# A change to a kernel

A Trainium2 kernel in raw Bass. Each change is traced through the code before it is run; then its result is given, and at the end why.

## The inputs

From the reference program:

~~~python
kernel_name = 'mk_seq_postln_d1_jaxref_r4_17ef04'
~~~

The reference program's inputs, by name, type and shape:

~~~text
L0_attn_x: float32 [32, 512, 256]
L0_attn_Wk: float32 [256, 256]
L0_attn_Wv: float32 [256, 256]
L0_attn_Wr: float32 [256, 256]
L0_attn_Wo: float32 [256, 256]
L0_attn_spatial_decay: float32 [256]
L0_attn_spatial_first: float32 [256]
L0_attn_mix_k: float32 [256]
L0_attn_mix_v: float32 [256]
L0_attn_mix_r: float32 [256]
L0_ffn_attention_mask: float32 [4, 1, 1024, 1024]
L0_ffn_position_ids: int32 [4, 1024]
L0_ffn_router_w: float32 [256, 1]
L0_ffn_router_b: float32 [1]
L0_ffn_wq: float32 [256, 256]
L0_ffn_wk: float32 [256, 256]
L0_ffn_wv: float32 [256, 256]
L0_ffn_wo: float32 [256, 256]
L0_ffn_w1: float32 [256, 1024]
L0_ffn_w2: float32 [1024, 256]
L0_ffn_ln1: float32 [256]
L0_ffn_ln2: float32 [256]
~~~

## The kernel

This version passes the check below. Parts that the changes do not touch are left out, as marked.

~~~python
import concourse.bass as bass
from concourse import mybir
from contextlib import ExitStack
import numpy as np
def rwkv_then_selected_block_kernel(nc, x_tok, x_chan, w_attn, columns, mask_rows, positions,
                                    router_w, router_b, w_qk, w_v, w_o, w_up, w_down,
                                    rho_dram, idx_dram, out):
    fp32 = mybir.dt.float32
    i32 = mybir.dt.int32
    u32 = mybir.dt.uint32
    ALU = mybir.AluOpType
    ACT = mybir.ActivationFunctionType
    AX = mybir.AxisListType
    P = 128
    B, T, C = x_tok.shape
    CC = C // P
    TJ = T // P
    HALF = C // 4
    EPS = 1e-5
    DEN_EXP = 32
    LN2 = 0.6931471805599453
    K = T // 8
    KC = K - 1
    NP = B // 2
    H, HD = 16, 16
    F = w_up.shape[1]
    FC = F // P
    GP = 2
    NG = NP // GP
    MB = mask_rows.shape[0] // 2 // 1024
    TWO_PI_INV = 0.15915494309189535
    C1, C2, C3 = 6.28125, 0.0019340515136718750, 1.2556659146474e-06
    PI = 3.1415925
    HALF_PI = 1.5707963267948966
    MAGIC = 12582912.0
    NEG = -3.0e38
    ctx = ExitStack()
    with ctx:
        def sb(name, shape, dt=fp32):
            return ctx.enter_context(nc.sbuf_tensor(name, shape, dt))
        def sem(name):
            return ctx.enter_context(nc.semaphore(name))
        wa = sb("wa", [P, 4, CC, C])
        wqk = sb("wqk", [P, CC, 2 * C])
        wv = sb("wv", [P, CC, C])
        wo = sb("wo", [P, CC, C])
        wup = sb("wup", [P, CC, F])
        wdn = sb("wdn", [P, FC, C])
        ident = sb("ident", [P, P])
        cols = sb("cols", [P, 4 * CC + 3])
        uw = cols[:, 0:2 * CC].rearrange("p (a c) -> p a c", c=CC)
        gains = cols[:, 2 * CC:4 * CC].rearrange("p (a c) -> p a c", c=CC)
# ... lines 53 to 64 left out
        ARENA = 34000
        arena = sb("arena", [P, ARENA])
        top = [0]
        def place(*shape):
            n = 1
            for s in shape:
                n *= s
            a = arena[:, top[0]:top[0] + n]
            top[0] += n
            assert top[0] <= ARENA, top[0]
            if len(shape) == 2:
                a = a.rearrange("p (a b) -> p a b", b=shape[1])
            elif len(shape) == 3:
                a = a.rearrange("p (a b c) -> p a b c", b=shape[1], c=shape[2])
            return a
        def both(*shape):
            return [place(*shape), place(*shape)]
        xs = [place(T) for _ in range(4)]
# ... lines 83 to 100 left out
        ps = ctx.enter_context(nc.psum_tensor("ps", [P, 8, 512], fp32))
# ... lines 102 to 130 left out
        xsel = place(NP, C)
        x1 = place(NP, C)
# ... lines 133 to 140 left out
        hn = both(C)
        hnT = both(CC, P)
        rq = both(2 * C)
        rtmp = place(2 * C)
        qT = both(CC, P)
        kblk = [place(CC, 2 * P) for _ in range(2)]
        vblk = [place(2, H // 2 * 34) for _ in range(2)]
        sc = place(H, K)
        mx = both(H)
        pr = both(H, K)
        pT = both(TJ, 2 * P)
        rd = both(H)
        osb = both(C)
        oT = both(CC, P)
# ... lines 155 to 241 left out
        hnT_done = sem("hnT_done")
        qk_ready = sem("qk_ready")
        v_ready2 = sem("v_ready2")
        rope_done = sem("rope_done")
        vblk_done = sem("vblk_done")
        qk_turned = sem("qk_turned")
        qT_done = sem("qT_done")
        kblk_done = sem("kblk_done")
        scores_ready = sem("scores_ready")
        s_done = sem("s_done")
        mx_done = sem("mx_done")
        sub_done = sem("sub_done")
        exp_done = sem("exp_done")
        p_turned = sem("p_turned")
        pT_done = sem("pT_done")
        pv_ready = sem("pv_ready")
        rd_done = sem("rd_done")
        o_done = sem("o_done")
        o_turned = sem("o_turned")
        oT_done = sem("oT_done")
        wo_ready = sem("wo_ready")
        x1_done = sem("x1_done")
# ... lines 264 to 287 left out
        def rstd_of(tile, at):
            return tile[:, at.n:at.n + 1] if isinstance(at.n, int) else tile[:, bass.ts(at.n, 1)]
        def pair_at(g, i):
            return slice(GP * g.n + i, GP * g.n + i + 1) if isinstance(g.n, int) else bass.ds(g.n * GP + i, 1)
        def first_part_over(eng):
            for par in range(2):
                eng.wait_ge(row_out[par], 16 * (B // 2))
        block = ctx.enter_context(nc.Block())
        RING = 4
        DEPTH = 3
        def periods(eng, period):
            for k in range(RING):
                period(At(0, k))
            with eng.Fori(1, B // RING) as i:
                for k in range(RING):
                    period(At(i, k))
            for k in range(DEPTH):
                period(At(B // RING, k))
        class At:
            def __init__(self, i, k, ring=RING):
                self.i, self.k, self.ring = i + k // ring, k % ring, ring
                self.n = self.i * ring + self.k
                self.par, self.turn = self.k % 2, self.i * (ring // 2) + self.k // 2
            def back(self, d):
                return At(self.i, self.k - d, self.ring)
            def exists(self):
                return not isinstance(self.n, int) or 0 <= self.n < B
            def below(self, count):
                return not isinstance(self.n, int) or self.n < count
            def had(self, d):
                return not isinstance(self.n, int) or self.n >= d
        def pairs(eng, period):
            for k in range(RING):
                period(At(0, k))
            with eng.Fori(1, NP // RING) as i:
                for k in range(RING):
                    period(At(i, k))
            period(At(NP // RING, 0))
        def by_twos(eng, count, step):
            for k in range(2):
                step(At(0, k, 2))
            with eng.Fori(1, count // 2 - 1) as i:
                for k in range(2):
                    step(At(i, k, 2))
            for k in range(2):
                step(At(count // 2 - 1, k, 2))
        def plain(eng, step):
            for k in range(RING):
                step(At(0, k))
            with eng.Fori(1, NP // RING) as i:
                for k in range(RING):
                    step(At(i, k))
        @block.sync
        def _(sp):
# ... lines 342 to 344 left out
            def load_channels(s):
                if s.had(RING):
                    sp.wait_ge(r_ready, s.n - (RING - 1))
                else:
                    sp.wait_ge(edges_zero, 2 * RING)
                sp.dma_start(xs[s.k][0:HALF, 1:T], x_chan[s.n, 0:HALF, 0:T - 1]).then_inc(chan_in[s.k], 16)
                sp.dma_start(xs[s.k][HALF:P, 0:T - 1], x_chan[s.n, HALF:P, 1:T]).then_inc(chan_in[s.k], 16)
                sp.dma_start(xc[s.k][:, :, :], chan_v[s.n]).then_inc(chan_in[s.k], 16)
            def load_tokens(s):
                if s.had(2):
                    sp.wait_ge(row_out[s.par], 16 * s.turn)
                sp.dma_start(xt[s.par][:, :, :], tok_v[s.n]).then_inc(tok_in[s.par], 16)
            def period(at):
                if at.back(-2).exists():
                    load_channels(at.back(-2))
                if at.had(1):
                    load_tokens(at.back(1))
# ... lines 362 to 366 left out
            for dst, src in ((wqk, w_qk), (wv, w_v), (wo, w_o), (wup, w_up), (wdn, w_down)):
                sp.dma_start(dst[:, :, :], src.rearrange("(c p) o -> p c o", p=P)).then_inc(w2_in, 16)
            with sp.Fori(1, B // RING - 1) as i:
                for k in range(RING):
# ... lines 371 to 385 left out
        def _(pool):
            g = nc.gpsimd
            g.memset(ident[:, :], 0.0).then_inc(ident_made, 1)
            pool.wait_ge(ident_made, 1)
            g.affine_select(out=ident[:, :], in_=ident[:, :], compare_op=ALU.not_equal, fill=1.0,
# ... lines 391 to 396 left out
            for d in range(HD // 2):
                g.memset(inv[:, d:d + 1], float(1.0 / np.float32(10000.0) ** np.float32(2.0 * d / HD))).then_inc(inv_made, 1)
            g.memset(blk[:, :], 0.25).then_inc(blk_made, 1)
            pool.wait_ge(blk_made, 1)
            g.affine_select(out=blk[:, :], in_=blk[:, :], compare_op=ALU.is_ge, fill=0.0, base=0,
                            pattern=[[-HD, P // HD]], channel_multiplier=1).then_inc(blk_made, 1)
            pool.wait_ge(blk_made, 2)
            g.affine_select(out=blk[:, :], in_=blk[:, :], compare_op=ALU.is_ge, fill=0.0, base=HD - 1,
# ... lines 405 to 407 left out
            def wait_apart(semaphore, value):
                pool.wait_ge(semaphore, value)
                if not isinstance(value, int):
                    g.tensor_tensor(tick[:, :], mhalf[:, 0:1], phalf[:, 0:1], ALU.add)
            def differences_of(s):
                pool.wait_ge(chan_in[s.k], 48 * (s.i + 1))
                if s.had(2):
                    pool.wait_ge(r_ready, s.n - 1)
                g.tensor_tensor(diff[:, :], xc[s.k][:, 0, :], xs[s.k][:, :], ALU.subtract).then_inc(diff_made, 1)
                wait_apart(diff_made, s.n + 1)
                for m in range(3):
                    last = g.tensor_scalar(xm[s.par][:, m, :], diff[:, :], mix[:, m:m + 1], 0.0, ALU.mult, ALU.add)
                last.then_inc(scaled, 1)
            def mixes_of(s):
                pool.wait_ge(scaled, s.n + 1)
                for m in range(3):
                    last = g.tensor_tensor(xm[s.par][:, m, :], xm[s.par][:, m, :], xs[s.k][:, :], ALU.add)
                last.then_inc(mixed, 1)
            def log_sum_of(s):
                pool.wait_ge(ls_done, s.n + 1)
                g.tensor_tensor(ld[s.par][:, :, :], ld[s.par][:, :, :], er[s.par][:, :, :], ALU.add).then_inc(sum_done, 1)
            def scale_of(s):
                pool.wait_ge(t2_done, s.n + 1)
                if s.had(2):
                    pool.wait_ge(rows_done, s.n - 1)
                g.tensor_tensor(s2[s.par][:, :], t2[s.par][:, :], mhalf[:, 0:TJ], ALU.pow).then_inc(s2_done, 1)
            differences_of(At(0, 0))
            mixes_of(At(0, 0))
            def period(at):
                nxt = at.back(-1)
                if nxt.exists():
                    differences_of(nxt)
                if nxt.exists():
                    mixes_of(nxt)
                if at.had(3) and at.back(3).exists():
                    scale_of(at.back(3))
                if at.had(1) and at.back(1).exists():
                    log_sum_of(at.back(1))
# ... lines 446 to 452 left out
            def store_group(n):
                pool.wait_ge(outr_done, n + 1)
                for q in range(GP * n, GP * (n + 1)):
                    g.indirect_dma_start(out_rows, bass.IndirectOffsetOnAxis(ap=row_i[:, q:q + 1], axis=0),
                                         outr[:, q, :], None).then_inc(scattered, 16)
# ... lines 458 to 483 left out
        def _(pe):
            mm = nc.tensor.matmul
            def projections(s):
                pe.wait_ge(mixed, s.n + 1)
                for m, ps, ready, used in ((0, psK, k_ready, ek_done), (1, psV, v_ready, ekv_done), (2, psR, r_ready, er_done)):
                    if s.had(1):
                        pe.wait_ge(used, s.n)
                    for o in range(CC):
                        for c in range(CC):
                            rhs = xm[s.par][:, m, :] if c == 0 else xc[s.k][:, c, :]
                            last = mm(ps[:, o, :], wa[:, m, c, o * P:(o + 1) * P], rhs, start=(c == 0), stop=(c == CC - 1))
                    last.then_inc(ready, 1)
            def outputs(s):
                pe.wait_ge(g_ready, s.n + 1)
                if s.had(1):
                    pe.wait_ge(y_added, s.n)
                for j in range(TJ):
                    for c in range(CC):
                        last = mm(psY[:, j, :], gg[s.par][:, c, j * P:(j + 1) * P], wa[:, 3, c, :], start=(c == 0), stop=(c == CC - 1))
                last.then_inc(y_ready, 1)
            def period(at):
                if at.exists():
                    projections(at)
                if at.had(2) and at.back(2).exists():
                    outputs(at.back(2))
# ... lines 509 to 522 left out
            def mask_turn(at):
                pe.wait_ge(mrow_in[at.k], 16 * (at.i + 1))
                if at.had(2):
                    pe.wait_ge(mt_copied, at.n - 1)
                for c in range(TJ):
                    last = nc.tensor.transpose(ps[:, at.par, c * P:(c + 1) * P], mrow[at.k][:, c * P:(c + 1) * P], ident[:, :])
                last.then_inc(mt_turned, 1)
            def mask_pick(at):
                pe.wait_ge(mt_copied, at.n + 1)
                pe.wait_ge(oh_made, at.n + 1)
                if at.had(2):
                    pe.wait_ge(mall_done, at.n - 1)
                for b in range(2):
                    for c in range(TJ):
                        last = mm(ps[b * K:(b + 1) * K, 2 + at.par, 0:K], mrt[at.par][:, c, b * K:(b + 1) * K],
                                  oh[at.par][:, c, b * K:(b + 1) * K], start=(c == 0), stop=(c == TJ - 1))
                last.then_inc(mm_done, 1)
            mask_turn(At(0, 0))
            def mask_period(at):
                if at.back(-1).below(NP):
                    mask_turn(at.back(-1))
                mask_pick(at)
# ... lines 545 to 548 left out
                    mask_period(At(i, k))
            for k in range(RING):
                mask_period(At(NP // RING - 1, k))
            def hn_turn(at):
                pe.wait_ge(hn_made, at.n + 1)
                if at.had(1):
                    pe.wait_ge(hnT_done, at.n)
                for c in range(CC):
                    last = nc.tensor.transpose(ps[:, 6, c * P:(c + 1) * P], hn[at.par][:, c * P:(c + 1) * P], ident[:, :])
                last.then_inc(hn_turned, 1)
            def scores(at):
                pe.wait_ge(qT_done, at.n + 1)
                pe.wait_ge(kblk_done, at.n + 1)
                if at.had(1):
                    pe.wait_ge(s_done, at.n)
                for b in range(2):
                    for c in range(CC):
                        for t in range(4):
                            rows = slice(32 * t, 32 * t + 32)
                            keys = kblk[at.par][rows, c, :].rearrange("p (h k) -> p h k", h=2)
                            last = mm(ps[b * K:(b + 1) * K, t, c * P:(c + 1) * P].rearrange("p (h k) -> p h k", h=2),
                                      qT[at.par][rows, c, b * K:(b + 1) * K], keys[:, :, b * K:(b + 1) * K], start=True, stop=True)
                last.then_inc(scores_ready, 1)
            def projections2(at):
                pe.wait_ge(hnT_done, at.n + 1)
                if at.had(2):
                    pe.wait_ge(x1_done, at.n - 1)
                for c in range(CC):
                    last = mm(ps[:, 7, :], hnT[at.par][:, c, :], wqk[:, c, :], start=(c == 0), stop=(c == CC - 1))
                last.then_inc(qk_ready, 1)
                if at.had(2):
                    pe.wait_ge(o_done, at.n - 1)
                for c in range(CC):
                    last = mm(ps[:, 4, 0:C], hnT[at.par][:, c, :], wv[:, c, :], start=(c == 0), stop=(c == CC - 1))
                last.then_inc(v_ready2, 1)
            def p_turn(at):
                pe.wait_ge(exp_done, at.n + 1)
                if at.had(1):
                    pe.wait_ge(pT_done, at.n)
                for t in range(4):
                    for c in range(CC):
                        last = nc.tensor.transpose(ps[:, t, 256 + c * P:256 + (c + 1) * P],
                                                   pr[at.par].rearrange("p h k -> p (h k)")[:, (t * CC + c) * P:(t * CC + c + 1) * P], ident[:, :])
                last.then_inc(p_turned, 1)
            def qk_turn(at):
                pe.wait_ge(rope_done, at.n + 1)
                if at.had(1):
                    pe.wait_ge(qT_done, at.n)
                    pe.wait_ge(kblk_done, at.n)
                for c in range(4):
                    last = nc.tensor.transpose(ps[:, 5, c * P:(c + 1) * P], rq[at.par][:, c * P:(c + 1) * P], ident[:, :])
                last.then_inc(qk_turned, 1)
            def values(at, before):
                pe.wait_ge(pT_done, at.n + 1)
                pe.wait_ge(vblk_done, before)
                for b in range(2):
                    for hp in range(H // 2):
                        t, c = hp % 4, hp // 4
                        last = mm(ps[b * K:(b + 1) * K, 4, hp * 34:(hp + 1) * 34], pT[at.par][:, t, c * P + b * K:c * P + (b + 1) * K],
                                  vblk[at.par][:, b, hp * 34:(hp + 1) * 34], start=True, stop=True)
                last.then_inc(pv_ready, 1)
            def o_turn(at):
                pe.wait_ge(o_done, at.n + 1)
                if at.had(1):
                    pe.wait_ge(oT_done, at.n)
                for c in range(CC):
                    last = nc.tensor.transpose(ps[:, 6, 256 + c * P:256 + (c + 1) * P], osb[at.par][:, c * P:(c + 1) * P], ident[:, :])
                last.then_inc(o_turned, 1)
            def o_project(at):
                pe.wait_ge(oT_done, at.n + 1)
                for c in range(CC):
                    last = mm(ps[:, 7, 0:C], oT[at.par][:, c, :], wo[:, c, :], start=(c == 0), stop=(c == CC - 1))
                last.then_inc(wo_ready, 1)
            def att_period(at):
                new, old = at.below(NP), at.had(1)
                if new:
                    hn_turn(at)
                if old:
                    scores(at.back(1))
                if new:
                    projections2(at)
                if old:
                    p_turn(at.back(1))
                if new:
                    qk_turn(at)
                if old:
                    values(at.back(1), at.n + 1 if new else at.n)
                    o_turn(at.back(1))
                    o_project(at.back(1))
            pe.wait_ge(w2_in, 5 * 16)
            pairs(pe, att_period)
            def hn2_turn(at):
                pe.wait_ge(hn2_made, at.n + 1)
                if at.had(2):
                    pe.wait_ge(h2T_done, at.n - 1)
                for c in range(CC):
                    last = nc.tensor.transpose(ps[:, 6 + at.par, c * P:(c + 1) * P], hn2[at.par][:, c * P:(c + 1) * P], ident[:, :])
                last.then_inc(hn2_turned, 1)
            plain(pe, hn2_turn)
            def up(g):
                pe.wait_ge(h2T_done, GP * (g.n + 1))
                for k in range(FC // 2):
                    if g.had(1):
                        pe.wait_ge(gelu_done, FC // 2 * (g.n - 1) + k + 1)
                    for h in range(2):
                        f = 2 * k + h
                        for c in range(CC):
                            last = mm(ps[:, k, h * GP * P:(h + 1) * GP * P], wup[:, c, f * P:(f + 1) * P],
                                      h2T[:, c, bass.ts(g.n, GP * P)], start=(c == 0), stop=(c == CC - 1))
                    last.then_inc(up_ready, 1)
            def down(g):
                pe.wait_ge(gelu_done, FC // 2 * (g.n + 1))
                if g.had(2):
                    pe.wait_ge(x2_read, g.n - 1)
                for i in range(GP):
                    for f in range(FC):
                        last = mm(ps[:, 4 + g.par, i * C:(i + 1) * C], uT[g.par][:, f, i * P:(i + 1) * P], wdn[:, f, :],
                                  start=(f == 0), stop=(f == FC - 1))
                last.then_inc(dn_ready, 1)
            def mlp_period(g):
                if g.back(-1).below(NG):
                    up(g.back(-1))
                down(g)
# ... lines 672 to 674 left out
        def _(act):
            a = nc.scalar
            a.preload_act_table_set("natural_log_exp_and_others")
            act.wait_ge(small_in, 3 * 16)
            a.activation(euw[:, :, :], uw, ACT.Exp, scale=1.0 / T).then_inc(eu_made, 1)
            act.wait_ge(consts_made, 4)
            def exp_k_of(s):
                act.wait_ge(k_ready, s.n + 1)
                if s.had(2):
                    act.wait_ge(den_done, s.n - 1)
                a.activation(ek[s.par][:, :, :], psK[:, :, :], ACT.Exp).then_inc(ek_done, 1)
            def exp_r_of(s):
                act.wait_ge(r_ready, s.n + 1)
                if s.had(2):
                    act.wait_ge(sum_done, s.n - 1)
                a.activation(er[s.par][:, :, :], psR[:, :, :], ACT.Exp, scale=-1.0).then_inc(er_done, 1)
            def ln_den_of(s):
                act.wait_ge(den_done, s.n + 1)
                if s.had(2):
                    act.wait_ge(g_ready, s.n - 1)
                a.activation(ld[s.par][:, :, :], bb[s.par][:, :, :], ACT.Ln, scale=2.0 ** -DEN_EXP).then_inc(ld_done, 1)
            def ln_gate_of(s):
                act.wait_ge(clamp_done, s.n + 1)
                a.activation(er[s.par][:, :, :], er[s.par][:, :, :], ACT.Ln, bias=1.0).then_inc(ls_done, 1)
            def reciprocal_of(s):
                act.wait_ge(sum_done, s.n + 1)
                a.activation(ld[s.par][:, :, :], ld[s.par][:, :, :], ACT.Exp, scale=-1.0, bias=lnbias[:, 0:1]).then_inc(rec_done, 1)
            def rows_of(s):
                act.wait_ge(nm_done, s.n + 1)
                for j in range(TJ):
                    last = a.activation(xt[s.par][:, j, :], xt[s.par][:, j, :], ACT.Identity,
                                        scale=s2[s.par][:, j:j + 1], bias=nm[s.par][:, j:j + 1])
                last.then_inc(rows_done, 1)
                act.wait_ge(rows_done, s.n + 1)
                act.dma_start(out_v[s.n], xt[s.par][:, :, :]).then_inc(row_out[s.par], 16)
            def period(at):
                if at.exists():
                    exp_k_of(at)
                if at.had(1) and at.back(1).exists():
                    reciprocal_of(at.back(1))
                if at.exists():
                    exp_r_of(at)
                    ln_den_of(at)
                    ln_gate_of(at)
                if at.had(3) and at.back(3).exists():
                    rows_of(at.back(3))
# ... lines 721 to 726 left out
            act.wait_ge(ssq_done, 1)
            a.activation(rstd[:, :], ssq[:, :], ACT.Ln, scale=1.0 / C, bias=lnbias[:, 1:2]).then_inc(rstd_done, 1)
            act.wait_ge(rstd_done, 1)
            a.activation(rstd[:, :], rstd[:, :], ACT.Exp, scale=-0.5).then_inc(rstd_done, 1)
            def mask_copy(at):
                act.wait_ge(mt_turned, at.n + 1)
                if at.had(2):
                    act.wait_ge(mm_done, at.n - 1)
                a.activation(mrt[at.par].rearrange("p c k -> p (c k)"), ps[:, at.par, :], ACT.Copy).then_inc(mt_copied, 1)
            plain(act, mask_copy)
            def hnT_copy(at):
                act.wait_ge(hn_turned, at.n + 1)
                if at.had(2):
                    act.wait_ge(v_ready2, at.n - 1)
                for c in range(CC):
                    last = a.activation(hnT[at.par][:, c, :], ps[:, 6, c * P:(c + 1) * P], ACT.Copy, scale=gains[:, 0, c:c + 1])
                last.then_inc(hnT_done, 1)
            def v_copy(at):
                act.wait_ge(v_ready2, at.n + 1)
                if at.had(2):
                    act.wait_ge(pv_ready, at.n - 1)
                for b in range(2):
                    for h in range(2):
                        dst = vblk[at.par][h * K:(h + 1) * K, b, :].rearrange("p (n d) -> p n d", d=34)[:, :, h * HD:(h + 1) * HD]
                        src = ps[b * K:(b + 1) * K, 4, 0:C].rearrange("p (n d) -> p n d", d=2 * HD)[:, :, h * HD:(h + 1) * HD]
                        last = a.activation(dst, src, ACT.Copy)
                last.then_inc(vblk_done, 1)
            def exp_p(at):
                act.wait_ge(sub_done, at.n + 1)
                if at.had(2):
                    act.wait_ge(p_turned, at.n - 1)
                a.activation(pr[at.par][:, :, 0:KC], sc[:, :, 0:KC], ACT.Exp).then_inc(exp_done, 1)
            def q_copy(at):
                act.wait_ge(qk_turned, at.n + 1)
                if at.had(2):
                    act.wait_ge(scores_ready, at.n - 1)
                a.activation(qT[at.par].rearrange("p c k -> p (c k)"), ps[:, 5, 0:CC * P], ACT.Copy).then_inc(qT_done, 1)
            def k_copy(at):
                for h in range(2):
                    last = a.activation(kblk[at.par][:, :, h * P:(h + 1) * P], ps[:, 5, CC * P:2 * CC * P].rearrange("p (c k) -> p c k", c=CC),
                                        ACT.Copy, scale=bm[:, h:h + 1])
                last.then_inc(kblk_done, 1)
            def pT_copy(at):
                act.wait_ge(p_turned, at.n + 1)
                if at.had(2):
                    act.wait_ge(pv_ready, at.n - 1)
                a.activation(pT[at.par], ps[:, 0:4, 256:512], ACT.Copy).then_inc(pT_done, 1)
            def oT_copy(at):
                act.wait_ge(o_turned, at.n + 1)
                if at.had(2):
                    act.wait_ge(wo_ready, at.n - 1)
                a.activation(oT[at.par].rearrange("p c k -> p (c k)"), ps[:, 6, 256:512], ACT.Copy).then_inc(oT_done, 1)
            def att_period(at):
                new, old = at.below(NP), at.had(1)
                if new:
                    hnT_copy(at)
                    v_copy(at)
                if old:
                    exp_p(at.back(1))
                if new:
                    q_copy(at)
                    k_copy(at)
                if old:
                    pT_copy(at.back(1))
                    oT_copy(at.back(1))
            act.wait_ge(bm_made, 1)
            act.wait_ge(zero_made, 1)
            pairs(act, att_period)
            act.wait_ge(ssq2_done, 1)
            a.activation(rstd2[:, :], ssq[:, :], ACT.Ln, scale=1.0 / C, bias=lnbias[:, 1:2]).then_inc(rstd2_done, 1)
            act.wait_ge(rstd2_done, 1)
            a.activation(rstd2[:, :], rstd2[:, :], ACT.Exp, scale=-0.5).then_inc(rstd2_done, 1)
            a.preload_act_table(ACT.Gelu_apprx_tanh)
            def h2T_copy(at):
                act.wait_ge(hn2_turned, at.n + 1)
                for c in range(CC):
                    last = a.activation(h2T[:, c, bass.ts(at.n, P)], ps[:, 6 + at.par, c * P:(c + 1) * P], ACT.Copy, scale=gains[:, 1, c:c + 1])
                last.then_inc(h2T_done, 1)
            plain(act, h2T_copy)
            def gelu_of(g):
                if g.had(2):
                    act.wait_ge(dn_ready, g.n - 1)
                for k in range(FC // 2):
                    act.wait_ge(up_ready, FC // 2 * g.n + k + 1)
                    a.activation(uT[g.par][:, 2 * k:2 * k + 2, :].rearrange("p f n -> p (f n)"), ps[:, k, :], ACT.Gelu_apprx_tanh).then_inc(gelu_done, 1)
            by_twos(act, NG, gelu_of)
        @block.vector
        def _(dve):
# ... lines 815 to 854 left out
            def clamp_of(s):
                dve.wait_ge(er_done, s.n + 1)
                v.tensor_scalar(er[s.par][:, :, :], er[s.par][:, :, :], 2.0 ** 62, None, ALU.min).then_inc(clamp_done, 1)
            def gate_of(s):
                par = s.par
                dve.wait_ge(rec_done, s.n + 1)
                if s.had(2):
                    dve.wait_ge(y_ready, s.n - 1)
                dve.wait_ge(num_done, s.n + 1)
                for c in range(CC):
                    last = v.tensor_tensor(gg[par][:, c, :].rearrange("p (j q) -> p q j", j=TJ),
                                           aa[par][:, c, :].rearrange("p (q j) -> p q j", j=TJ),
                                           ld[par][:, c, :].rearrange("p (q j) -> p q j", j=TJ), ALU.mult)
                last.then_inc(g_ready, 1)
# ... lines 869 to 888 left out
            def shift_of(s):
                dve.wait_ge(s2_done, s.n + 1)
                v.scalar_tensor_tensor(nm[s.par][:, :], stat[s.par][:, :, 0], -1.0, s2[s.par][:, :], ALU.mult, ALU.mult).then_inc(nm_done, 1)
            def period(at):
                if at.exists():
                    recurrence_of(at)
                if at.exists():
                    clamp_of(at)
                if at.had(1) and at.back(1).exists():
                    gate_of(at.back(1))
                if at.had(3) and at.back(3).exists():
                    shift_of(at.back(3))
                if at.had(2) and at.back(2).exists():
                    statistics_of(at.back(2))
            periods(dve, period)
            n_chain = [0]
            def link(ins):
                n_chain[0] += 1
                ins.then_inc(dve_chain, 1)
                dve.wait_ge(dve_chain, n_chain[0])
# ... lines 909 to 915 left out
            link(v.tensor_tensor(by_j, stats_all[:, :, :, 2], tok[0], ALU.mult))
            v.tensor_scalar(tokall[:, 3, :], tokall[:, 3, :], rbb[:, 0:1], None, ALU.add).then_inc(w_ready, 1)
            dve.wait_ge(root_out, 1)
            v.tensor_tensor(tok[2], tok[0], tok[1], ALU.mult).then_inc(rho_ready, 1)
# ... lines 920 to 947 left out
            link(v.tensor_copy(posf[:, :], posg[:, :]))
            dve.wait_ge(inv_made, HD // 2)
            HF = HD // 2
            link(v.tensor_tensor(ang[:, :].rearrange("p (n d) -> p n d", d=HF), posf[:, :].unsqueeze(2).to_broadcast([P, NP, HF]),
# ... lines 952 to 967 left out
            def one_hot(at):
                if at.had(2):
                    dve.wait_ge(mm_done, at.n - 1)
                v.tensor_tensor(oh[at.par], ib[:, at.n, :].unsqueeze(1).to_broadcast([P, TJ, P]),
                                tcol[:, :].unsqueeze(2).to_broadcast([P, TJ, P]), ALU.is_equal).then_inc(oh_made, 1)
            def mask_keep(at):
                dve.wait_ge(mm_done, at.n + 1)
                v.tensor_copy(mall[:, at.n, :], ps[:, 2 + at.par, 0:K]).then_inc(mall_done, 1)
            def mask_period(at):
                if at.back(-1).below(NP):
                    one_hot(at.back(-1))
                mask_keep(at)
# ... lines 980 to 988 left out
            dve.wait_ge(rstd_done, 2)
            dve.wait_ge(mall_done, NP)
            dve.wait_ge(sin_done, 1)
            for par in range(2):
                link(v.memset(vblk[par], 0.0))
                for h in range(2):
                    link(v.memset(vblk[par][h * K:(h + 1) * K, :, :].rearrange("p b (n d) -> p (b n) d", d=34)[:, :, 32 + h:33 + h], 1.0))
                link(v.memset(pr[par][:, :, KC:K], 0.0))
            v.memset(rd[0], 0.0).then_inc(zero_made, 1)
            def normed(at):
                if at.had(2):
                    dve.wait_ge(hn_turned, at.n - 1)
                v.tensor_scalar(hn[at.par], xsel[:, at.n, :], rstd_of(rstd, at), None, ALU.mult).then_inc(hn_made, 1)
            def softmax_in(at):
                dve.wait_ge(scores_ready, at.n + 1)
                if at.had(1):
                    dve.wait_ge(exp_done, at.n)
                mask = mall[:, at.n, :].unsqueeze(1).unsqueeze(1).to_broadcast([P, 4, 4, K])
                v.tensor_tensor(sc.rearrange("p (t h) k -> p t h k", t=4), ps[:, 0:4, 0:256].rearrange("p t (h k) -> p t h k", k=K),
                                mask, ALU.add).then_inc(s_done, 1)
                dve.wait_ge(s_done, at.n + 1)
                v.tensor_reduce(mx[at.par], sc[:, :, 0:KC], AX.X, ALU.max).then_inc(mx_done, 1)
                dve.wait_ge(mx_done, at.n + 1)
                v.tensor_tensor(sc[:, :, 0:KC], sc[:, :, 0:KC], mx[at.par].unsqueeze(2).to_broadcast([P, H, KC]),
                                ALU.subtract).then_inc(sub_done, 1)
            def rope(at):
                dve.wait_ge(qk_ready, at.n + 1)
                if at.had(2):
                    dve.wait_ge(qk_turned, at.n - 1)
                src = ps[:, 7, :].rearrange("p (h a d) -> p h a d", a=2, d=HF)
                dst = rq[at.par].rearrange("p (h a d) -> p h a d", a=2, d=HF)
                tmp = rtmp.rearrange("p (h a d) -> p h a d", a=2, d=HF)
                cos = trg[:, 0, at.n, :].unsqueeze(1)
                sin = trg[:, 1, at.n, :].unsqueeze(1)
                v.tensor_tensor(dst, src, cos.unsqueeze(1).to_broadcast([P, 2 * H, 2, HF]), ALU.mult)
                for half in range(2):
                    last = v.tensor_tensor(tmp[:, :, half, :], src[:, :, 1 - half, :], sin.to_broadcast([P, 2 * H, HF]), ALU.mult)
                last.then_inc(rope_part, 1)
                dve.wait_ge(rope_part, at.n + 1)
                for half, op in ((0, ALU.subtract), (1, ALU.add)):
                    last = v.tensor_tensor(dst[:, :, half, :], dst[:, :, half, :], tmp[:, :, half, :], op)
                last.then_inc(rope_done, 1)
            def output_of(at):
                dve.wait_ge(pv_ready, at.n + 1)
                o = ps[:, 4, 0:H // 2 * 34].rearrange("p (n d) -> p n d", d=34)
                v.reciprocal(rd[at.par].rearrange("p (n h) -> p n h", h=2), o[:, :, 32:34]).then_inc(rd_done, 1)
                dve.wait_ge(rd_done, at.n + 1)
                if at.had(2):
                    dve.wait_ge(o_turned, at.n - 1)
                v.tensor_tensor(osb[at.par].rearrange("p (n h d) -> p n h d", h=2, d=HD), o[:, :, 0:32].rearrange("p n (h d) -> p n h d", h=2),
                                rd[at.par].rearrange("p (n h) -> p n h", h=2).unsqueeze(3).to_broadcast([P, H // 2, 2, HD]),
                                ALU.mult).then_inc(o_done, 1)
            def residual(at):
                dve.wait_ge(wo_ready, at.n + 1)
                v.tensor_tensor(x1[:, at.n, :], ps[:, 7, 0:C], xsel[:, at.n, :], ALU.add).then_inc(x1_done, 1)
            def att_period(at):
                new, old = at.below(NP), at.had(1)
                if old:
                    softmax_in(at.back(1))
                if new:
                    rope(at)
                if at.back(-1).below(NP):
                    normed(at.back(-1))
                if old:
                    output_of(at.back(1))
                    residual(at.back(1))
            normed(At(0, 0))
            for k in range(RING):
                att_period(At(0, k))
            with dve.Fori(1, NP // RING - 1) as i:
                for k in range(RING):
                    att_period(At(i, k))
            for k in range(RING + 1):
                att_period(At(NP // RING - 1, k))
            dve.wait_ge(x1_done, NP)
            link(v.tensor_tensor(sq2, x1, x1, ALU.mult))
            v.tensor_tensor(xshare, xsel, sel[:, 3, :].unsqueeze(2).to_broadcast([P, NP, C]), ALU.mult)
            v.reduce_sum(ssq[:, :], sq2, AX.X).then_inc(ssq2_done, 1)
            dve.wait_ge(rstd2_done, 2)
            def normed2(at):
                if at.had(2):
                    dve.wait_ge(hn2_turned, at.n - 1)
                v.tensor_scalar(hn2[at.par], x1[:, at.n, :], rstd_of(rstd2, at), None, ALU.mult).then_inc(hn2_made, 1)
            plain(dve, normed2)
            def finish(g):
                x2g, f, pair0 = x2[g.par], fst[:, g.par, :, :], bass.ts(g.n, GP)
                dve.wait_ge(dn_ready, g.n + 1)
                v.tensor_tensor(x2g, ps[:, 4 + g.par, :].rearrange("p (i c) -> p i c", c=C), x1[:, pair0, :], ALU.add).then_inc(x2_read, 1)
                dve.wait_ge(x2_read, g.n + 1)
                v.tensor_tensor(x2g, x2g, sel[:, 2, pair0].unsqueeze(2).to_broadcast([P, GP, C]), ALU.mult).then_inc(x2_weighted, 1)
                dve.wait_ge(x2_weighted, g.n + 1)
                v.tensor_tensor(x2g, x2g, xshare[:, pair0, :], ALU.add).then_inc(x2_done, 1)
                dve.wait_ge(x2_done, g.n + 1)
                for i in range(GP):
# ... lines 1083 to 1089 left out
                dve.wait_ge(fag_done, g.n + 1)
                v.tensor_scalar(f[:, :, 8], f[:, :, 7], EPS, None, ALU.add).then_inc(fvar_done, 1)
                dve.wait_ge(fpow_done, g.n + 1)
                for i in range(GP):
# ... lines 1094 to 1097 left out
def kernel(**inputs):
# ... lines 1099 to 1122 left out
    aps = [nc.dram_tensor(n, a.shape, mb.dt.from_np(a.dtype), kind="ExternalInput").ap() for n, a in arrays.items()]
    rho = nc.dram_tensor("rho_scratch", (x.shape[0] * x.shape[1], 1), mb.dt.float32).ap()
    idx = nc.dram_tensor("idx_scratch", (32, 64), mb.dt.float32).ap()
    out = nc.dram_tensor("out", x.shape, mb.dt.float32, kind="ExternalOutput").ap()
# ... lines 1127 to 1129 left out
~~~

## The check

Each version is built for the chip and then run in the instruction-level simulator with its race detector on. The run must end, and the outputs must be finite and agree with the reference within bounds. A version can fail by a data race, a semaphore race, a deadlock, NaN or inf, wrong values, a read of memory that it has not written, or a refusal by the build. The simulator fills memory that was never written with NaN and refuses most reads of bytes that still belong to an earlier tile.

## Change 1, to the kernel above

~~~diff
--- before.py
+++ after.py
@@ -17,6 +17,7 @@
     TJ = T // P
     HALF = C // 4
     EPS = 1e-5
+    RING = 4
     DEN_EXP = 32
     LN2 = 0.6931471805599453
     K = T // 8
@@ -144,11 +145,11 @@
         rtmp = place(2 * C)
         qT = both(CC, P)
         kblk = [place(CC, 2 * P) for _ in range(2)]
-        vblk = [place(2, H // 2 * 34) for _ in range(2)]
+        vblk = [place(2, H // 2 * 34) for _ in range(RING)]
         sc = place(H, K)
         mx = both(H)
         pr = both(H, K)
-        pT = both(TJ, 2 * P)
+        pT = both(H // 2, P)
         rd = both(H)
         osb = both(C)
         oT = both(CC, P)
@@ -293,7 +294,6 @@
             for par in range(2):
                 eng.wait_ge(row_out[par], 16 * (B // 2))
         block = ctx.enter_context(nc.Block())
-        RING = 4
         DEPTH = 3
         def periods(eng, period):
             for k in range(RING):
@@ -314,15 +314,18 @@
                 return not isinstance(self.n, int) or 0 <= self.n < B
             def below(self, count):
                 return not isinstance(self.n, int) or self.n < count
+            def is_pair(self, back):
+                return not isinstance(self.n, int) or 0 <= self.n - back < NP
             def had(self, d):
                 return not isinstance(self.n, int) or self.n >= d
         def pairs(eng, period):
             for k in range(RING):
                 period(At(0, k))
-            with eng.Fori(1, NP // RING) as i:
+            with eng.Fori(1, NP // RING - 1) as i:
                 for k in range(RING):
                     period(At(i, k))
-            period(At(NP // RING, 0))
+            for k in range(RING + 3):
+                period(At(NP // RING - 1, k))
         def by_twos(eng, count, step):
             for k in range(2):
                 step(At(0, k, 2))
@@ -549,18 +552,46 @@
                     mask_period(At(i, k))
             for k in range(RING):
                 mask_period(At(NP // RING - 1, k))
+            def project_qk(at):
+                pe.wait_ge(hnT_done, at.n + 1)
+                if at.had(1):
+                    pe.wait_ge(rope_done, at.n)
+                for c in range(CC):
+                    last = mm(ps[:, 7, :], hnT[at.par][:, c, :], wqk[:, c, :], start=(c == 0), stop=(c == CC - 1))
+                last.then_inc(qk_ready, 1)
+            def project_v(at):
+                if at.had(3):
+                    pe.wait_ge(o_done, at.n - 2)
+                for c in range(CC):
+                    last = mm(ps[:, 4, 0:C], hnT[at.par][:, c, :], wv[:, c, :], start=(c == 0), stop=(c == CC - 1))
+                last.then_inc(v_ready2, 1)
+            def p_turn(at):
+                pe.wait_ge(exp_done, at.n + 1)
+                for t in range(4):
+                    for c in range(CC):
+                        last = nc.tensor.transpose(ps[:, t // 2, (t % 2 * CC + c) * P:(t % 2 * CC + c + 1) * P],
+                                                   pr[at.par].rearrange("p h k -> p (h k)")[:, (t * CC + c) * P:(t * CC + c + 1) * P], ident[:, :])
+                last.then_inc(p_turned, 1)
+            def o_turn(at):
+                pe.wait_ge(o_done, at.n + 1)
+                if at.had(1):
+                    pe.wait_ge(x1_done, at.n)
+                for c in range(CC):
+                    last = nc.tensor.transpose(ps[:, 6, c * P:(c + 1) * P], osb[at.par][:, c * P:(c + 1) * P], ident[:, :])
+                last.then_inc(o_turned, 1)
             def hn_turn(at):
                 pe.wait_ge(hn_made, at.n + 1)
-                if at.had(1):
-                    pe.wait_ge(hnT_done, at.n)
-                for c in range(CC):
-                    last = nc.tensor.transpose(ps[:, 6, c * P:(c + 1) * P], hn[at.par][:, c * P:(c + 1) * P], ident[:, :])
+                if at.had(2):
+                    pe.wait_ge(qT_done, at.n - 1)
+                    pe.wait_ge(kblk_done, at.n - 1)
+                for c in range(CC):
+                    last = nc.tensor.transpose(ps[:, 5, c * P:(c + 1) * P], hn[at.par][:, c * P:(c + 1) * P], ident[:, :])
                 last.then_inc(hn_turned, 1)
             def scores(at):
                 pe.wait_ge(qT_done, at.n + 1)
                 pe.wait_ge(kblk_done, at.n + 1)
                 if at.had(1):
-                    pe.wait_ge(s_done, at.n)
+                    pe.wait_ge(pT_done, at.n)
                 for b in range(2):
                     for c in range(CC):
                         for t in range(4):
@@ -569,73 +600,46 @@
                             last = mm(ps[b * K:(b + 1) * K, t, c * P:(c + 1) * P].rearrange("p (h k) -> p h k", h=2),
                                       qT[at.par][rows, c, b * K:(b + 1) * K], keys[:, :, b * K:(b + 1) * K], start=True, stop=True)
                 last.then_inc(scores_ready, 1)
-            def projections2(at):
-                pe.wait_ge(hnT_done, at.n + 1)
-                if at.had(2):
-                    pe.wait_ge(x1_done, at.n - 1)
-                for c in range(CC):
-                    last = mm(ps[:, 7, :], hnT[at.par][:, c, :], wqk[:, c, :], start=(c == 0), stop=(c == CC - 1))
-                last.then_inc(qk_ready, 1)
-                if at.had(2):
-                    pe.wait_ge(o_done, at.n - 1)
-                for c in range(CC):
-                    last = mm(ps[:, 4, 0:C], hnT[at.par][:, c, :], wv[:, c, :], start=(c == 0), stop=(c == CC - 1))
-                last.then_inc(v_ready2, 1)
-            def p_turn(at):
-                pe.wait_ge(exp_done, at.n + 1)
-                if at.had(1):
-                    pe.wait_ge(pT_done, at.n)
-                for t in range(4):
-                    for c in range(CC):
-                        last = nc.tensor.transpose(ps[:, t, 256 + c * P:256 + (c + 1) * P],
-                                                   pr[at.par].rearrange("p h k -> p (h k)")[:, (t * CC + c) * P:(t * CC + c + 1) * P], ident[:, :])
-                last.then_inc(p_turned, 1)
-            def qk_turn(at):
+            def qk_turn(at, hn_before):
                 pe.wait_ge(rope_done, at.n + 1)
-                if at.had(1):
-                    pe.wait_ge(qT_done, at.n)
-                    pe.wait_ge(kblk_done, at.n)
+                pe.wait_ge(hnT_done, hn_before)
                 for c in range(4):
                     last = nc.tensor.transpose(ps[:, 5, c * P:(c + 1) * P], rq[at.par][:, c * P:(c + 1) * P], ident[:, :])
                 last.then_inc(qk_turned, 1)
-            def values(at, before):
+            def values(at, v_before):
                 pe.wait_ge(pT_done, at.n + 1)
-                pe.wait_ge(vblk_done, before)
+                pe.wait_ge(vblk_done, v_before)
                 for b in range(2):
                     for hp in range(H // 2):
-                        t, c = hp % 4, hp // 4
-                        last = mm(ps[b * K:(b + 1) * K, 4, hp * 34:(hp + 1) * 34], pT[at.par][:, t, c * P + b * K:c * P + (b + 1) * K],
-                                  vblk[at.par][:, b, hp * 34:(hp + 1) * 34], start=True, stop=True)
+                        last = mm(ps[b * K:(b + 1) * K, 4, hp * 34:(hp + 1) * 34], pT[at.par][:, hp % 4 * CC + hp // 4, b * K:(b + 1) * K],
+                                  vblk[at.k][:, b, hp * 34:(hp + 1) * 34], start=True, stop=True)
                 last.then_inc(pv_ready, 1)
-            def o_turn(at):
-                pe.wait_ge(o_done, at.n + 1)
-                if at.had(1):
-                    pe.wait_ge(oT_done, at.n)
-                for c in range(CC):
-                    last = nc.tensor.transpose(ps[:, 6, 256 + c * P:256 + (c + 1) * P], osb[at.par][:, c * P:(c + 1) * P], ident[:, :])
-                last.then_inc(o_turned, 1)
-            def o_project(at):
+            def project_o(at):
                 pe.wait_ge(oT_done, at.n + 1)
                 for c in range(CC):
-                    last = mm(ps[:, 7, 0:C], oT[at.par][:, c, :], wo[:, c, :], start=(c == 0), stop=(c == CC - 1))
+                    last = mm(ps[:, 6, 0:C], oT[at.par][:, c, :], wo[:, c, :], start=(c == 0), stop=(c == CC - 1))
                 last.then_inc(wo_ready, 1)
             def att_period(at):
-                new, old = at.below(NP), at.had(1)
-                if new:
-                    hn_turn(at)
-                if old:
+                if at.below(NP):
+                    project_qk(at)
+                if at.is_pair(2):
+                    p_turn(at.back(2))
+                if at.below(NP):
+                    project_v(at)
+                if at.is_pair(3):
+                    o_turn(at.back(3))
+                if at.back(-1).below(NP):
+                    hn_turn(at.back(-1))
+                if at.is_pair(1):
                     scores(at.back(1))
-                if new:
-                    projections2(at)
-                if old:
-                    p_turn(at.back(1))
-                if new:
-                    qk_turn(at)
-                if old:
-                    values(at.back(1), at.n + 1 if new else at.n)
-                    o_turn(at.back(1))
-                    o_project(at.back(1))
+                if at.below(NP):
+                    qk_turn(at, at.n + 2 if at.back(-1).below(NP) else NP)
+                if at.is_pair(2):
+                    values(at.back(2), at.n + 1 if at.below(NP) else NP)
+                if at.is_pair(3):
+                    project_o(at.back(3))
             pe.wait_ge(w2_in, 5 * 16)
+            hn_turn(At(0, 0))
             pairs(pe, att_period)
             def hn2_turn(at):
                 pe.wait_ge(hn2_made, at.n + 1)
@@ -739,15 +743,15 @@
                 if at.had(2):
                     act.wait_ge(v_ready2, at.n - 1)
                 for c in range(CC):
-                    last = a.activation(hnT[at.par][:, c, :], ps[:, 6, c * P:(c + 1) * P], ACT.Copy, scale=gains[:, 0, c:c + 1])
+                    last = a.activation(hnT[at.par][:, c, :], ps[:, 5, c * P:(c + 1) * P], ACT.Copy, scale=gains[:, 0, c:c + 1])
                 last.then_inc(hnT_done, 1)
             def v_copy(at):
                 act.wait_ge(v_ready2, at.n + 1)
-                if at.had(2):
-                    act.wait_ge(pv_ready, at.n - 1)
+                if at.had(RING):
+                    act.wait_ge(pv_ready, at.n - RING + 1)
                 for b in range(2):
                     for h in range(2):
-                        dst = vblk[at.par][h * K:(h + 1) * K, b, :].rearrange("p (n d) -> p n d", d=34)[:, :, h * HD:(h + 1) * HD]
+                        dst = vblk[at.k][h * K:(h + 1) * K, b, :].rearrange("p (n d) -> p n d", d=34)[:, :, h * HD:(h + 1) * HD]
                         src = ps[b * K:(b + 1) * K, 4, 0:C].rearrange("p (n d) -> p n d", d=2 * HD)[:, :, h * HD:(h + 1) * HD]
                         last = a.activation(dst, src, ACT.Copy)
                 last.then_inc(vblk_done, 1)
@@ -770,25 +774,27 @@
                 act.wait_ge(p_turned, at.n + 1)
                 if at.had(2):
                     act.wait_ge(pv_ready, at.n - 1)
-                a.activation(pT[at.par], ps[:, 0:4, 256:512], ACT.Copy).then_inc(pT_done, 1)
+                a.activation(pT[at.par].rearrange("p n k -> p (n k)"), ps[:, 0:2, :].rearrange("p b k -> p (b k)"), ACT.Copy).then_inc(pT_done, 1)
             def oT_copy(at):
                 act.wait_ge(o_turned, at.n + 1)
                 if at.had(2):
                     act.wait_ge(wo_ready, at.n - 1)
-                a.activation(oT[at.par].rearrange("p c k -> p (c k)"), ps[:, 6, 256:512], ACT.Copy).then_inc(oT_done, 1)
+                a.activation(oT[at.par].rearrange("p c k -> p (c k)"), ps[:, 6, 0:C], ACT.Copy).then_inc(oT_done, 1)
             def att_period(at):
-                new, old = at.below(NP), at.had(1)
-                if new:
-                    hnT_copy(at)
+                if at.is_pair(2):
+                    pT_copy(at.back(2))
+                if at.below(NP):
                     v_copy(at)
-                if old:
-                    exp_p(at.back(1))
-                if new:
+                if at.is_pair(3):
+                    oT_copy(at.back(3))
+                if at.back(-1).below(NP):
+                    hnT_copy(at.back(-1))
+                if at.below(NP):
                     q_copy(at)
                     k_copy(at)
-                if old:
-                    pT_copy(at.back(1))
-                    oT_copy(at.back(1))
+                if at.is_pair(1):
+                    exp_p(at.back(1))
+            hnT_copy(At(0, 0))
             act.wait_ge(bm_made, 1)
             act.wait_ge(zero_made, 1)
             pairs(act, att_period)
@@ -989,10 +995,11 @@
             dve.wait_ge(rstd_done, 2)
             dve.wait_ge(mall_done, NP)
             dve.wait_ge(sin_done, 1)
+            for k in range(RING):
+                link(v.memset(vblk[k], 0.0))
+                for h in range(2):
+                    link(v.memset(vblk[k][h * K:(h + 1) * K, :, :].rearrange("p b (n d) -> p (b n) d", d=34)[:, :, 32 + h:33 + h], 1.0))
             for par in range(2):
-                link(v.memset(vblk[par], 0.0))
-                for h in range(2):
-                    link(v.memset(vblk[par][h * K:(h + 1) * K, :, :].rearrange("p b (n d) -> p (b n) d", d=34)[:, :, 32 + h:33 + h], 1.0))
                 link(v.memset(pr[par][:, :, KC:K], 0.0))
             v.memset(rd[0], 0.0).then_inc(zero_made, 1)
             def normed(at):
@@ -1040,26 +1047,21 @@
                                 ALU.mult).then_inc(o_done, 1)
             def residual(at):
                 dve.wait_ge(wo_ready, at.n + 1)
-                v.tensor_tensor(x1[:, at.n, :], ps[:, 7, 0:C], xsel[:, at.n, :], ALU.add).then_inc(x1_done, 1)
+                v.tensor_tensor(x1[:, at.n, :], ps[:, 6, 0:C], xsel[:, at.n, :], ALU.add).then_inc(x1_done, 1)
             def att_period(at):
-                new, old = at.below(NP), at.had(1)
-                if old:
+                if at.below(NP):
+                    rope(at)
+                if at.back(-2).below(NP):
+                    normed(at.back(-2))
+                if at.is_pair(1):
                     softmax_in(at.back(1))
-                if new:
-                    rope(at)
-                if at.back(-1).below(NP):
-                    normed(at.back(-1))
-                if old:
-                    output_of(at.back(1))
-                    residual(at.back(1))
+                if at.is_pair(2):
+                    output_of(at.back(2))
+                if at.is_pair(3):
+                    residual(at.back(3))
             normed(At(0, 0))
-            for k in range(RING):
-                att_period(At(0, k))
-            with dve.Fori(1, NP // RING - 1) as i:
-                for k in range(RING):
-                    att_period(At(i, k))
-            for k in range(RING + 1):
-                att_period(At(NP // RING - 1, k))
+            normed(At(0, 1))
+            pairs(dve, att_period)
             dve.wait_ge(x1_done, NP)
             link(v.tensor_tensor(sq2, x1, x1, ALU.mult))
             v.tensor_tensor(xshare, xsel, sel[:, 3, :].unsqueeze(2).to_broadcast([P, NP, C]), ALU.mult)
~~~

### Trace

1. The diff, hunk by hunk.
   - `RING = 4` moves up in the function.
   - `vblk` grows from two to `RING` buffers. `pT` becomes `both(H // 2, P)`.
   - `is_pair` is new. `pairs` loops `Fori(1, NP // RING - 1)`, then runs `range(RING + 3)`.
   - PE: the attention functions are rewritten over a four-deep order. Bank 5 holds hn and q/k turns, bank 6 holds o turn and o projection, bank 7 holds qk only, bank 4 holds v and values, and banks 0 and 1 hold the p turns.
   - ACT: source banks, the `vblk[at.k]` index and the period order change.
   - DVE: the memsets cover four `vblk`, `residual` reads bank 6, and the period order changes with two leading `normed` calls.

2. Shapes. Two blocks of K fill 128 partitions, so K=64, T=512 and TJ=4. The 512-wide `rq` gives C=256 and CC=2. Old `pT` held 4*256=1024 floats and new `pT` holds 8*128=1024. `vblk` is 2*8*34=544 floats, so the arena grows by 1088 floats (4352 bytes). The other `place` calls are partly left out, so the sum against `ARENA` cannot be formed. `RING` is now bound before `vblk` uses it, and `At`'s default still finds it.

3. Trip counts. The prologue covers n=0..3, the loop covers 4..NP-5, and the tail starts at `At(NP // RING - 1, 0)`, so its seven periods are n=NP-4..NP+2. At NP+2 `is_pair(3)` gives pair NP-1, the last. In the loop `back(-2)` reaches at most NP-3, which is legal. `back(3)` at n=4 is pair 1, where `had(2)` is taken as true and yields `wait_ge(wo_ready, 0)`, which is already met.

4. Does the `pT` layout still match? `p_turn` writes bank t//2, column block t%2*2+c; flattened over two banks that is block 2t+c. `pT_copy` copies 1024 floats flat from `ps[:, 0:2, :]`, which is contiguous. `values` reads `hp % 4 * CC + hp // 4`, which is 2t+c with the same t and c as before. ACT reads PSUM and writes SBUF, which is legal. Layout agrees.

5. Banks 0 to 3. In period n PE issues `p_turn(n-2)`, then `scores(n-1)`. Can `p_turn` overwrite scores still being read? It waits `exp_done` n-1; that exp follows `sub_done`, which follows `s_done` of pair n-2, so the read is over. The earlier `pT_copy(n-3)` was awaited by `scores(n-2)`. `scores(n-1)` waits `pT_done` n-1, so `pT_copy(n-2)` is over. The dropped `s_done` wait is contained in that chain.

6. Bank 4. `project_v(n)` waits `o_done` n-2, so `output_of(n-3)` has read the previous values. But `project_v(1)` and `project_v(2)` have no wait of their own: what protects `v_copy(0)` and `v_copy(1)`? `qk_turn(0)` waits `hnT_done` 2, which is `hnT_copy(1)`, and ACT issues that after `v_copy(0)`. The Trainium skill states that ScalarE is strict FIFO, so its completion covers `v_copy(0)`. `qk_turn(1)` waits 3 and covers `v_copy(1)` likewise. From n=3, `values(n-3)` in period n-1 waits `vblk_done` n, covering `v_copy(n-1)`. `values(n-2)` waits n+1 before overwriting v of pair n.
   In the tail there is no `project_v(NP)`, so does `values(NP-2)` overrun `output_of(NP-3)`? In period NP `o_turn(NP-3)` precedes it and waits `o_done` NP-2. At NP+1 `o_turn(NP-2)` waits NP-1. Both are ordered.

7. Bank 5. `hn_turn(n+1)` follows `qk_turn(n-1)` and waits `qT_done` and `kblk_done` n, so both readers of pair n-1 are done. For `hn_turn(1)`, `project_qk(0)` has already waited `hnT_done` 1. `qk_turn(n)` waits `hnT_done` n+2, so the copy of pair n+1 is out. In period NP-1 no `hn_turn` exists; which wait then guards `qk_turn(NP-1)` from `q_copy(NP-2)`? `scores(NP-2)` just before it waits both counts NP-1. Its `hn_before` is NP, which ACT reaches in period NP-2.

8. Banks 6 and 7. `o_turn(m)` waits `x1_done` m, so `residual(m-1)` has read bank 6. `project_o(m)` waits `oT_done` m+1 before overwriting the same columns. `project_qk(n)` waits `rope_done` n, and the last increment of `rope(n-1)` follows its PSUM reads. The later `hn2_turn` needs `hn2_made`, behind `x1_done` NP. Each accumulating pair of matmuls begins with start in its bank without another group between, so the zero-region rule for PSUM in the Trainium skill is respected.

9. SBUF reuse.
   - `vblk[n%4]`: `v_copy(n)` waits `pv_ready` n-3, so `values(n-4)` is done. `values(n-2)` uses `at.k` of its own pair. The memsets of all four precede `zero_made`, which ACT awaits before `pairs`; each memset is linked.
   - `hn`: `normed(n+2)` waits `hn_turned` n+1, covering `hn_turn(n)`. The first two writes use separate buffers.
   - `hnT`: `hnT_copy(n+1)` waits `v_ready2` n, covering both projections of n-1.
   - `pr`: `exp_p(m)` waits `p_turned` m-1. `sc`: `softmax_in(m)` waits `exp_done` m.
   - `qT`, `kblk`: `q_copy(n)` waits `scores_ready` n-1, and `k_copy` sits behind it on ACT.
   - `pT`, `osb`, `oT`, `rq` keep their two-back waits on `pv_ready`, `o_turned`, `wo_ready` and `qk_turned`.

10. Can the new order deadlock? Period 0: PE runs `hn_turn(0)` from `normed(0)`, ACT copies it, PE projects qk and v, and `hn_turn(1)` finds `normed(1)` ready. ACT does `v_copy(0)`, then `hnT_copy(1)`; DVE does `rope(0)`; `qk_turn(0)` follows. In a middle period, `scores(n-1)` needs `pT_copy(n-2)`, first on ACT, fed by the earlier `p_turn(n-2)`. `qk_turn(n)` needs ACT through `hnT_copy(n+1)`; this passes `oT_copy(n-3)`, fed by the earlier `o_turn`, and its old waits reach `project_o(n-5)`. `exp_p(n-1)` needs `softmax_in(n-1)`, whose preceding `normed(n+2)` needs only `hn_turn(n)`. `output_of(n-2)` and `residual(n-3)` need work later in the same PE period, and PE needs their results only in period n+1. In the tail every skipped call is skipped on all three engines. No cycle appears.

11. Semaphores: each attention semaphore is raised by one engine in pair order, and `link` counts its own longer chain, 14 instead of 8. First use of bank 5 comes after DVE's `rstd_done` and `mall_done` waits, well past the mask work.

12. The riskiest access is `project_v` into bank 4 at n=1 and 2, closed by `pe.wait_ge(hnT_done, hn_before)` in `qk_turn` together with ACT order. What remains is the partly unprinted arena total. The forecast is that the version passes.

Verdict before the run: it passes the check (chance of passing: 88 in 100).

### Result

The version passed the check.

## Why change 1 passed

A near version deadlocked:

~~~text
DeadlockException: Deadlock detected!
simulate(): machine quiescent with 21 timeline(s) still parked — deadlock:
  core 0 I-1357: parked on SemWait { wait: SyncWait { sync_type: semaphore, id: 183, ant_name: Some("hnT_done"), wait_mode: sem_ge_imm, wait_value: Some(4), wait_reg: None }, receive_overhead_ns: 29 }
  core 0 I-2799: parked on SemWait { wait: SyncWait { sync_type: semaphore, id: 198, ant_name: Some("pv_ready"), wait_mode: sem_ge_imm, wait_value: Some(1), wait_reg: None }, receive_overhead_ns: 8 }
[cut]
~~~

From that version to this one (the hunks that bear on the fault; 2 others are left out):

~~~diff
--- before.py
+++ after.py
@@ -145,5 +146,5 @@
         qT = both(CC, P)
         kblk = [place(CC, 2 * P) for _ in range(2)]
-        vblk = [place(2, H // 2 * 34) for _ in range(2)]
+        vblk = [place(2, H // 2 * 34) for _ in range(RING)]
         sc = place(H, K)
         mx = both(H)
@@ -613,5 +613,5 @@
                     for hp in range(H // 2):
                         last = mm(ps[b * K:(b + 1) * K, 4, hp * 34:(hp + 1) * 34], pT[at.par][:, hp % 4 * CC + hp // 4, b * K:(b + 1) * K],
-                                  vblk[at.par][:, b, hp * 34:(hp + 1) * 34], start=True, stop=True)
+                                  vblk[at.k][:, b, hp * 34:(hp + 1) * 34], start=True, stop=True)
                 last.then_inc(pv_ready, 1)
             def project_o(at):
@@ -748,9 +748,9 @@
             def v_copy(at):
                 act.wait_ge(v_ready2, at.n + 1)
-                if at.had(2):
-                    act.wait_ge(pv_ready, at.n - 1)
+                if at.had(RING):
+                    act.wait_ge(pv_ready, at.n - RING + 1)
                 for b in range(2):
                     for h in range(2):
-                        dst = vblk[at.par][h * K:(h + 1) * K, b, :].rearrange("p (n d) -> p n d", d=34)[:, :, h * HD:(h + 1) * HD]
+                        dst = vblk[at.k][h * K:(h + 1) * K, b, :].rearrange("p (n d) -> p n d", d=34)[:, :, h * HD:(h + 1) * HD]
                         src = ps[b * K:(b + 1) * K, 4, 0:C].rearrange("p (n d) -> p n d", d=2 * HD)[:, :, h * HD:(h + 1) * HD]
                         last = a.activation(dst, src, ACT.Copy)
@@ -996,8 +996,9 @@
             dve.wait_ge(mall_done, NP)
             dve.wait_ge(sin_done, 1)
+            for k in range(RING):
+                link(v.memset(vblk[k], 0.0))
+                for h in range(2):
+                    link(v.memset(vblk[k][h * K:(h + 1) * K, :, :].rearrange("p b (n d) -> p (b n) d", d=34)[:, :, 32 + h:33 + h], 1.0))
             for par in range(2):
-                link(v.memset(vblk[par], 0.0))
-                for h in range(2):
-                    link(v.memset(vblk[par][h * K:(h + 1) * K, :, :].rearrange("p b (n d) -> p (b n) d", d=34)[:, :, 32 + h:33 + h], 1.0))
                 link(v.memset(pr[par][:, :, KC:K], 0.0))
             v.memset(rd[0], 0.0).then_inc(zero_made, 1)
~~~

The easiest place to break was `v_copy`, which ACT issues ahead of `hnT_copy(at.back(-1))`. In period 2 PE reaches `qk_turn(2)`, waiting `hnT_done` 4, before `values(0)`; `hnT_copy(3)` supplies that count behind `v_copy(2)`.

With two `vblk` buffers `v_copy(2)` waits `pv_ready` 1, which only `values(0)` raises. PE waits for ACT and ACT for PE. The near version's message shows the two waits, `hnT_done` 4 and `pv_ready` 1; it names no function. By the code the first is `qk_turn(2)`; the second is the wait of `v_copy(2)`, or the same count awaited by DVE's `output_of(0)`, which is parked behind the same cycle.

Here `act.wait_ge(pv_ready, at.n - RING + 1)` starts at n=4. There it asks for 1, from `values(0)` in PE period 2, ahead of the `qk_turn(4)` that waits for ACT. Generally `v_copy(n)` needs `values(n-4)`, issued in period n-2. Four buffers and `vblk[at.k]` make the later wait safe for the data, and the memsets initialise all four.

In the kernel before the change, period 1 already ran `values(0)`, and `qk_turn` had no `hnT_done` wait, so two buffers did not close this cycle. The rule is from the code: an in-order queue must not wait on work that its partner issues behind a wait for that queue's later work. The message fits it. Not run on a chip.

The trace in hindsight. The forecast was right. Step 10 decided the outcome, but its middle-period walk followed `hnT_copy(n+1)` through `oT_copy(n-3)` and left out the `pv_ready` wait in `v_copy(n)`, the link that deadlocked the near version. Step 9 had the count, "`pv_ready` n-3", without placing `values(n-4)` in PE period n-2. Step 12 ranked bank 4 highest, a sound but different risk. The recounts agree: 1088 floats, 4352 bytes, 14 links against 8, last period NP+2. Step 2 rested on left-out `place` calls; the pass settles that arena doubt, and the doubt about a cycle, for the simulator.

To carry over. When a software pipeline is deepened by a stage, place each buffer-reuse wait in the period that issues its producer, and check that the producer does not sit behind a wait on the waiting engine's later work; here two buffers deadlocked and four did not.
